# Relational graph layer: normalised gathers, basis-weighted messages, destination sums, self loop

A Trainium2 kernel in raw Bass, and a series of changes to it. Each change is traced through the code, then its result is given.

Edges are handled in groups of four 128-row tiles. For each group gpsimd gathers rows of `x` into `xg`, a ring of three, the vector and scalar engines normalise and rectify them, and the tensor engine transposes them and multiplies them by the basis weights. One-hot edge types times `w_mix` give the per-edge coefficients in `mix`, with which the scalar engine, gpsimd and the vector engine combine the bases into messages that the sync queue stores in `msgs`. A second phase walks over windows of 128 nodes: message rows come back into `seg`, one-hot matrices in `pick` sum them by matmul on top of the self-loop product, and the results go to `out`, with a branch on `compact` for other destination layouts. Every engine runs its own stream, and counting semaphores alone order the engines and the DMAs.

## The inputs

The reference program's inputs, by name, type and shape:

~~~text
x: float32 [50000, 128]
src: int32 [50000]
dst: int32 [50000]
edge_type_32: int32 [50000]
edge_weight1: float32 [50000, 1]
L0_gnn_weight: float32 [8, 128, 128]
L0_gnn_w_comp: float32 [32, 8]
L0_gnn_loop_weight: float32 [128, 128]
L0_gnn_h_bias: float32 [128]
~~~

## The kernel

This version passes the check below. Parts that the changes do not touch are left out, as marked.

~~~python
from contextlib import ExitStack
import numpy as np
import concourse.bass as bass
from concourse import mybir
ALU = mybir.AluOpType
ACT = mybir.ActivationFunctionType
F32 = mybir.dt.float32
BF16 = mybir.dt.bfloat16
F16 = mybir.dt.float16
I32 = mybir.dt.int32
AX_X = mybir.AxisListType.X
P = 128
G = 4
RING = 3
TYPES = 7
EPS = 1e-5
CHUNKS = 2
DV = 2
NRING = 4
LRING = 8
SEG_P = 96
EARLY = 4
PICKED = 3
PREP = 7
PREP_STEPS = 14
PICK_STEP = PREP + EARLY * PREP_STEPS
SEG_STEP = 44
MODE_STORE = 40
SPAN = 8
ROW_STEPS = 8
ROW_EVERY = 4
def sweep(eng, count, step, ring=RING, peel=5, first=0):
    for g in range(first, count):
        step(g, g // ring, g % ring)
def hold(eng, passed):
    eng.sem_inc(passed, 1)
def round_before(n, q, k=1, ring=RING):
    return n + (q - k) // ring
def round_after(n, q, ring=RING):
    return n + (q + 1) // ring
def beyond(g, n):
    return isinstance(g, int) and g >= n
def is_before(g, n):
    return isinstance(g, int) and g < n
def tiles_of(edges):
    return -(-edges // (P * G)) * G
def pad_node(nodes):
    return -(-nodes // P) * P
def build_layer(nc, x, src, dst_cols, dst, dst_next, type_rows, norm, weight, mix_weight, loop_weight, bias, out):
    N, D = x.shape
    NT = src.shape[1]
    NG = NT // G
    EP = NT * P
    B = weight.shape[0]
    R = mix_weight.shape[0] // G
    F = loop_weight.shape[1]
    NW = -(-N // P)
    LAST = N - (NW - 1) * P
    NGW = -(-NW // G)
    SEG = SEG_P * CHUNKS
    BINS = NGW * G + SPAN
    EARLY_ROWS = LRING * G * SEG
    DST_PAD = pad_node(N)
    NODE_ROWS = (NW + 1) * P
    DUMMY = EP + NODE_ROWS
    ROWS = DUMMY + P
    C = F + 1
# ... lines 68 to 70 left out
    msgs = nc.dram_tensor("msgs", [ROWS, C], F32, kind="Internal").ap()
    mode = nc.dram_tensor("mode", [1, 1], I32, kind="Internal").ap()
    ctx = ExitStack()
    with ctx:
        def sb(name, shape, dt=F32):
            return ctx.enter_context(nc.sbuf_tensor(name, shape, dt))
        def psum(name, shape, dt=F32):
            return ctx.enter_context(nc.psum_tensor(name, shape, dt))
        def sem(name):
            return ctx.enter_context(nc.semaphore(name))
# ... lines 81 to 130 left out
        mv = sb("mv", [P, RING, DV, 2])
        squares = sb("squares", [P, RING, G - DV])
        neg_mean = sb("neg_mean", [P, RING, G])
        std = sb("std", [P, RING, G])
        h = sb("h", [P, RING, G, D])
        hT = sb("hT", [P, RING, G, P])
        idx = sb("idx", [P, RING, G], I32)
        hotT = sb("hotT", [P, RING, P])
        rstd = sb("rstd", [P, RING, G])
        gain = sb("gain", [P, RING, G])
        mix = sb("mix", [P, RING, G, B])
        z = sb("z", [P, RING, 3, F])
        u = sb("u", [P, RING, F])
# ... lines 144 to 170 left out
        win_ps = [y_ps[free_first][:, 0:G, :], y_ps[free_first][:, G:2 * G, :],
                  y_ps[free_next][:, 0:G, :], y_ps[free_next][:, G:2 * G, :]]
        hwT_ps = [hT_ps[:, :, :], mix_ps[:, :].rearrange("p (t e) -> p t e", t=G)]
        s_iotas = sem("s_iotas")
        passed = {e: sem(f"passed_{e}") for e in ("sp", "pool", "dve")}
        s_step = sem("s_step")
        s_src = sem("s_src")
        s_types = [sem(f"s_types{q}") for q in range(2)]
        s_norm = sem("s_norm")
        s_dst = sem("s_dst")
        s_dst_c = sem("s_dst_c")
        s_consts = sem("s_consts")
        s_weights = sem("s_weights")
# ... lines 184 to 187 left out
        s_limits = sem("s_limits")
        s_below = sem("s_below")
        s_bins = sem("s_bins")
        s_hist = sem("s_hist")
        s_start = sem("s_start")
        s_table = sem("s_table")
        s_idx = sem("s_idx")
        s_gather = [sem(f"s_gather{i}") for i in range(RING * G)]
        s_bn = sem("s_bn")
        s_mean = sem("s_mean")
        s_mean_act = sem("s_mean_act")
        s_squares = sem("s_squares")
        s_hot = sem("s_hot")
# ... lines 201 to 248 left out
        X_WIN = x[0:(NW - 1) * P, :].rearrange("(w p) d -> p w d", p=P)
        OUT_WIN = out[0:(NW - 1) * P, :].rearrange("(w p) d -> p w d", p=P)
        LAST_FULL = NW - 1 - (NGW - 1) * G
        block = ctx.enter_context(nc.Block())
        @block.sync
        def _(sp):
            def load_types(c):
                if c >= 2:
                    sp.wait_ge(s_hot, (c - 1) * TYPES)
                groups = min(TYPES, NG - c * TYPES)
                for j in range(G):
                    sp.dma_start(type_bc[R * j:R * j + R, c % 2, 0:groups, :],
                                 type_rows[j:j + 1, c * TYPES:c * TYPES + groups, :].to_broadcast([R, groups, P])
                                 ).then_inc(s_types[c % 2], 16)
            sp.dma_start(src_all[:, :], src).then_inc(s_src, 16)
            load_types(0)
            sp.dma_start(norm_all[:, :], norm).then_inc(s_norm, 16)
            sp.dma_start(dst_c[:, :], dst_cols).then_inc(s_dst_c, 16)
            def store_messages(g, n, q):
                sp.wait_ge(s_msg, g * G + G)
                sp.wait_ge(s_dst_col, g + 1)
# ... lines 270 to 275 left out
            def load_node_constants():
# ... lines 277 to 281 left out
                sp.dma_start(pick[SEG_P:SEG_P + 1, :, :, CHUNKS - 1, :].rearrange("p r j n -> p (r j) n"),
                             ones[SEG_P:SEG_P + 1, :].unsqueeze(1).to_broadcast([1, NRING * G, P])).then_inc(s_loop, 16)
            def load_windows(g, q, table, done, full=G, last=0):
                windows = full + (last > 0)
                _, rows = nc.values_load_multi_w_load_instructions(
                    table[0:1, bass.ds(g * G, windows)], (mybir.EngineType.SP,), min_val=0, max_val=ROWS - SEG,
                    skip_runtime_bounds_check_because="first_row is clamped to EP - SEG or counts compacted rows")
                for j, row in enumerate(rows):
                    sp.dma_start(seg[0:SEG_P, q, j, :, :].rearrange("p c f -> p (c f)"),
                                 msgs[bass.ds(row, SEG), :].rearrange("(p c) f -> p (c f)", c=CHUNKS)
                                 ).then_inc(done, 16)
            for g in range(NG):
                store_messages(g, g // RING, g % RING)
# ... lines 295 to 305 left out
            for q in range(RING):
                sp.wait_ge(s_stored[q], 16 * len(range(q, NG, RING)))
            with sp.If(compact > 0):
                with sp.Fori(0, NW + 2) as w:
                    sp.wait_ge(c_zero, w + 1)
                    hold(sp, passed["sp"])
                    sp.dma_start(msgs[bass.ds(w * P + EP, P), :], cz[:, :]).then_inc(c_zero_st, 16)
                with sp.Fori(0, NT) as t:
                    sp.dma_start(cm[:, :], msgs[bass.ds(t * P, P), :]).then_inc(c_load, 16)
                    sp.wait_ge(c_st, t * 16 + 16)
                    hold(sp, passed["sp"])
                sp.wait_ge(n_rel, EARLY)
                for q in range(LRING):
                    sp.wait_ge(n_seg[q], 16 * G)
                    load_windows(q, q, row_tab, c_reload)
            def reload_windows(g, n, q, full=G, last=0):
                sp.wait_ge(n_res, g - (LRING - 1))
                load_windows(g, q, row_tab, n_seg[q], full, last)
            sweep(sp, NGW - 1, reload_windows, LRING, LRING, LRING)
            g = NGW - 1
            reload_windows(g, g // LRING, g % LRING, LAST_FULL, LAST)
        @block.gpsimd
        def _(pool):
            nc.gpsimd.iota(iota_i[:, :], [[1, P]], base=0, channel_multiplier=0).then_inc(s_iotas, 1)
            nc.gpsimd.iota(part_i[:, :], [[0, 1]], base=0, channel_multiplier=1).then_inc(s_iotas, 1)
            nc.gpsimd.iota(win_i[:, :], [[P, BINS]], base=0, channel_multiplier=0).then_inc(s_iotas, 1)
            pool.wait_ge(s_src, 16)
            def add_pair(t, r):
                pool.wait_ge(s_z, t + 1)
                nc.gpsimd.tensor_tensor(u[:, r, :], z[:, r, 0, :], z[:, r, 1, :], ALU.add).then_inc(s_u, 1)
            def dst_column(g, n, q):
                if not is_before(g, RING):
                    pool.wait_ge(s_stored[q], n * 16)
                nc.gpsimd.tensor_copy(msg[:, q, :, F:C], dst_c[:, bass.ds(g * G, G)].unsqueeze(2)).then_inc(s_dst_col, 1)
            def gains(g, q):
                if is_before(g, 1):
                    pool.wait_ge(s_norm, 16)
                pool.wait_ge(s_rstd, g + 1)
                if not is_before(g, RING):
                    pool.wait_ge(s_mix, g - (RING - 1))
                nc.gpsimd.tensor_tensor(gain[:, q, :], norm_all[:, bass.ds(g * G, G)], rstd[:, q, :],
                                        ALU.mult).then_inc(s_gain, 1)
            def relative(g, n, q, done, windows=G):
                r = q % NRING
                nc.gpsimd.tensor_tensor(rel[:, r, 0:windows, :], seg[0:SEG_P, q, 0:windows, :, F],
                                        win_off[0:SEG_P, bass.ds(g * G, windows)].unsqueeze(2).to_broadcast(
                                            [SEG_P, windows, CHUNKS]), ALU.subtract).then_inc(done, 1)
            def ask_x(g):
                pool.dma_start(xw[:, g, :, :], X_WIN[:, g * G:(g + 1) * G, :]).then_inc(n_x[g], 16)
            def early_windows(g):
                for w in range(EARLY):
                    if g == PREP + w * PREP_STEPS - 4:
                        ask_x(w)
                    if g == PICK_STEP - 7 + w:
                        pool.wait_ge(n_seg[w], 16 * G)
                        relative(w, 0, w, n_rel)
            def gathers(g, n, q):
                if not beyond(g, NG):
                    if not is_before(g, RING):
                        pool.wait_ge(s_gather[q * G + G - 1], n * 16)
                    nc.gpsimd.tensor_copy(idx[:, q, :], src_all[:, bass.ds(g * G, G)]).then_inc(s_idx, 1)
                    pool.wait_ge(s_idx, g + 1)
                    if not is_before(g, RING):
                        pool.wait_ge(s_relu, g * G - (RING - 1) * G)
                if g == 2:
                    gains(0, 0)
                for j in range(G):
                    if not beyond(g, NG):
                        nc.gpsimd.indirect_dma_start(
                            xg[:, q, j, :], None, x, bass.IndirectOffsetOnAxis(ap=idx[:, q, j:j + 1], axis=0)
                        ).then_inc(s_gather[q * G + j], 16)
                    if j == 2 and not is_before(g, 3):
                        gains(g - 2, (q - 2) % RING)
                    if not is_before(g, 3):
                        add_pair(g * G + (j - 3 * G), (q * G + j) % RING)
                if not is_before(g, 2):
                    if is_before(g, 3):
                        pool.wait_ge(s_dst_c, 16)
                    dst_column(g - 2, round_before(n, q, 2), (q - 2) % RING)
                early_windows(g)
            sweep(pool, NG, gathers)
            gathers(NG, NG // RING, NG % RING)
# ... lines 388 to 396 left out
            with pool.If(compact > 0):
                pool.wait_ge(c_zero_st, (NW + 2) * 16)
                with pool.Fori(0, NT) as t:
                    pool.wait_ge(c_idx, t + 1)
                    hold(pool, passed["pool"])
                    nc.gpsimd.indirect_dma_start(
                        ccur[:, :], None, msgs, bass.IndirectOffsetOnAxis(ap=cidx[:, :], axis=0)).then_inc(c_cur, 16)
                    pool.wait_ge(c_new, t + 1)
                    hold(pool, passed["pool"])
                    nc.gpsimd.indirect_dma_start(
                        msgs, bass.IndirectOffsetOnAxis(ap=cidx[:, :], axis=0), ccur[:, :], None).then_inc(c_st, 16)
                    pool.wait_ge(c_st, t * 16 + 16)
                pool.wait_ge(c_reload, LRING * G * 16)
                pool.wait_ge(n_pick, PICKED)
                for g in range(EARLY):
                    relative(g, 0, g, c_rel)
                pool.wait_ge(c_pick, PICKED)
            def store_results(g, q, full=G, last=0):
                r = q % NRING
                pool.wait_ge(n_res, g + 1)
                if full:
                    pool.dma_start(OUT_WIN[:, bass.ds(g * G, full), :], res[:, r, 0:full, :]).then_inc(n_out[r], 16)
                if last:
                    pool.dma_start(out[(NW - 1) * P:N, :], res[0:last, r, full, :]).then_inc(n_out[r], 16)
            def load_x(g, n, q, full=G, last=0):
                store_results(g - LRING, q)
                if full:
                    pool.dma_start(xw[:, q, 0:full, :], X_WIN[:, bass.ds(g * G, full), :]).then_inc(n_x[q], 16)
                if last:
                    pool.dma_start(xw[0:last, q, full, :], x[(NW - 1) * P:N, :]).then_inc(n_x[q], 16)
                window_relative(g - LAG, round_before(n, q, LAG, LRING), (q - LAG) % LRING)
            LAG = 3
            def window_relative(g, n, q, windows=G):
                pool.wait_ge(n_seg[q], n * (16 * G) + 16 * windows)
                if not is_before(g, NRING):
                    pool.wait_ge(n_pick, g - (NRING - 1))
                relative(g, n, q, n_rel, windows)
            for g in range(EARLY, LRING - LAG):
                window_relative(g, 0, g)
            sweep(pool, NGW - 1, load_x, LRING, LRING, LRING)
            last_g = NGW - 1
            load_x(last_g, last_g // LRING, last_g % LRING, LAST_FULL, LAST)
            for g in range(NGW - LRING, last_g):
                ahead = g + LRING - LAG
                if ahead < NGW:
                    window_relative(ahead, ahead // LRING, ahead % LRING, G if ahead < last_g else LAST_FULL + 1)
                store_results(g, g % NRING)
            store_results(last_g, last_g % NRING, LAST_FULL, LAST)
            for r in range(NRING):
                pool.wait_ge(n_out[r], 16 * (len(range(r, NGW, NRING)) + (r == last_g % NRING and LAST_FULL > 0)))
        @block.scalar
        def _(act):
            def scale_bases(g, q, j):
                t, r = g * G + j, (q * G + j) % RING
                if j == 0:
                    act.wait_ge(s_mix, g + 1)
                if not is_before(g, 1) or j >= RING:
                    act.wait_ge(s_a, g * (2 * G) + 2 * (j - RING + 1))
                act.wait_ge(s_y_high, t + 1)
                nc.scalar.activation(z[:, r, 2, :], y_ps[r][:, B // 2, :], ACT.Copy,
                                     scale=mix[:, q, j, B // 2:B // 2 + 1]).then_inc(s_z_high, 1)
                act.wait_ge(s_y, t + 1)
                for b in range(2):
                    ins = nc.scalar.activation(z[:, r, b, :], y_ps[r][:, b, :], ACT.Copy, scale=mix[:, q, j, b:b + 1])
                ins.then_inc(s_z, 1)
            def group_means(g, n, q):
                if not is_before(g, RING):
# ... lines 464 to 466 left out
                for j in range(DV, G):
                    act.wait_ge(s_gather[q * G + j], n * 16 + 16)
                    nc.scalar.activation(h[:, q, j, :], xg[:, q, j, :], ACT.Copy, scale=-1.0 / D,
                                         accum_out=neg_mean[:, q, j:j + 1]).then_inc(s_mean_act, 1)
# ... lines 471 to 475 left out
            def window_std(g, q):
                r = q % NRING
                act.wait_ge(n_mv, g + 1)
                nc.scalar.activation(nstd[:, r, :], nmv[:, r, :, 1], ACT.Sqrt, bias=eps_col[:, 0:1]).then_inc(n_std, 1)
            def window_relu(q, j):
                r = q % NRING
                return nc.scalar.activation(hw[:, r, j, :], xw[:, q, j, :], ACT.Relu, bias=shift[:, r, j:j + 1],
                                            scale=nrstd[:, r, j:j + 1])
# ... lines 484 to 489 left out
            def early_windows(g):
                for w in range(EARLY):
                    s = g - PREP - w * PREP_STEPS
                    if s == 9:
                        window_std(w, w)
                    if 14 <= s < 14 + G:
                        if s == 14:
                            act.wait_ge(n_shift, w + 1)
                        ins = window_relu(w, s - 14)
                        if s == 13 + G:
                            ins.then_inc(n_h, 1)
            def step(g, n, q):
                def mixing(j):
                    if not is_before(g, 1):
                        scale_bases(g - 1, (q - 1) % RING, j)
                def normalised(tiles):
                    for j in tiles:
                        nc.scalar.activation(h[:, q, j, :], xg[:, q, j, :], ACT.Relu,
                                             bias=neg_mean[:, q, j:j + 1]).then_inc(s_relu, 1)
                mixing(0)
                act.wait_ge(s_mean, g + 1)
                act.wait_ge(s_squares, (g + 1) * (G - DV))
                if not is_before(g, RING):
                    act.wait_ge(s_hT, g - (RING - 1))
                normalised(range(0, G // 2))
                if not is_before(g, RING):
                    act.wait_ge(s_rstd, g - (RING - 1))
                nc.scalar.activation(std[:, q, 0:DV], mv[:, q, :, 1], ACT.Sqrt, bias=eps_col[:, 0:1])
                nc.scalar.activation(std[:, q, DV:G], squares[:, q, :], ACT.Sqrt, bias=eps_col[:, 0:1],
                                     scale=1.0 / D).then_inc(s_std, 1)
                mixing(1)
                normalised(range(G // 2, G))
                mixing(2)
                act.wait_ge(s_hT, g + 1)
                if not is_before(g, RING):
                    act.wait_ge(s_y, g * G - (RING - 1) * G)
                nc.scalar.activation(hT[:, q, :, :], hT_ps[:, :, :], ACT.Copy).then_inc(s_hT_sb, 1)
                if not beyond(g, NG - 1):
                    group_means(g + 1, round_after(n, q), (q + 1) % RING)
                mixing(3)
                if not beyond(g, NG - 1):
                    group_squares(g + 1, (q + 1) % RING)
                early_windows(g)
# ... lines 533 to 551 left out
            scale_bases(NG - 1, (NG - 1) % RING, 3)
            def node_step(g, n, q, ahead=True):
                act.wait_ge(n_shift, g + 1)
                if not is_before(g, NRING):
                    act.wait_ge(n_hT, g - (NRING - 1))
                for j in range(G):
                    ins = window_relu(q, j)
                ins.then_inc(n_h, 1)
                if ahead:
                    window_std(g + 1, q + 1)
# ... lines 562 to 568 left out
        def _(pe):
            def count_bins(half):
                counts = y_ps[RING - 1][0:1, 0:B // 2, :].rearrange("p b f -> p (b f)")
                pe.wait_ge(s_bins, half + 1)
                for k in range(half * (SPAN // 2), (half + 1) * (SPAN // 2)):
                    nc.tensor.matmul(counts[:, 0:BINS], ones16[:, :], bin_count[:, k, :],
                                     start=k == 0, stop=k == SPAN - 1)
                if half == 1:
                    nc.tensor.matmul(counts[:, BINS:BINS + 1], ones16[:, :], bad16[:, :],
                                     start=True, stop=True).then_inc(s_hist, 1)
            pe.wait_ge(s_weights, 16 * 2)
            def products(g, q, j):
                r = (q * G + j) % RING
                if not is_before(g, 1) or j >= RING:
                    pe.wait_ge(s_a, g * (2 * G) + 2 * (j - RING + 1))
                elif j == RING - 1:
                    pe.wait_ge(s_meta, 1)
                for b0, done in ((B // 2, s_y_high), (0, s_y)):
                    nc.tensor.matmul(y_ps[r][:, b0:b0 + B // 2, :], hT[:, q, j, :],
                                     w_all[:, b0:b0 + B // 2, :], start=True, stop=True).then_inc(done, 1)
            def step(g, n, q):
                def messages(j):
                    if not is_before(g, 1):
                        if j == 0:
                            pe.wait_ge(s_hT_sb, g)
                        products(g - 1, (q - 1) % RING, j)
                messages(0)
                messages(1)
                messages(2)
                pe.wait_ge(s_hot, g + 1)
                if not is_before(g, 1):
                    pe.wait_ge(s_mix, g)
                nc.tensor.matmul(mix_ps[:, P:P + G * B], hotT[:, q, :], w_mix[:, :],
                                 start=True, stop=True).then_inc(s_mix_ps, 1)
                if is_before(g, 1):
                    count_bins(0)
                pe.wait_ge(s_relu, g * G + G)
                for j in range(G):
                    mm = nc.tensor.transpose(hT_ps[:, j, :], h[:, q, j, :], ident[:, :])
                mm.then_inc(s_hT, 1)
                messages(3)
# ... lines 610 to 613 left out
            def window_transposes(g, q):
                pe.wait_ge(n_h, g + 1)
                for j in range(G):
                    mm = nc.tensor.transpose(hwT_ps[q % 2][:, j, :], hw[:, q % NRING, j, :], ident[:, :])
                mm.then_inc(n_hT, 1)
            pe.wait_ge(s_table, 16)
            compact = pe.value_load(mode, min_val=0, max_val=1)
            pe.wait_ge(s_hT_sb, NG)
            window_transposes(0, 0)
            products(NG - 1, (NG - 1) % RING, 0)
            products(NG - 1, (NG - 1) % RING, 1)
            pe.wait_ge(s_mix, NG)
            window_transposes(1, 1)
            products(NG - 1, (NG - 1) % RING, 2)
            products(NG - 1, (NG - 1) % RING, 3)
            with pe.If(compact > 0):
                pe.wait_ge(n_hT_sb, 2)
                with pe.Fori(0, NT) as t:
                    pe.wait_ge(c_dst, t + 1)
                    nc.tensor.transpose(hT_ps[:, 0, :], cdst[:, :], ident[:, :]).then_inc(c_row, 1)
                    pe.wait_ge(c_step, t * 7 + 1)
                    nc.tensor.matmul(mix_ps[:, 0:F], ceq[:, :], cm[:, 0:F], start=True, stop=True).then_inc(c_sum, 1)
                pe.wait_ge(c_pick, PICKED)
            def window_sums(g, q, windows=G):
                r = q % NRING
                pe.wait_ge(n_hT_sb, g + 1)
                pe.wait_ge(n_pick, g + 1)
                if not is_before(g, NRING):
                    pe.wait_ge(n_res, g - (NRING - 1))
                else:
                    pe.wait_ge(s_a, 2 * (NT - 2 + g // 2))
                for j in range(windows):
                    y = win_ps[r][:, j, :]
                    nc.tensor.matmul(y, hwT[:, r, j, :], w_loop[:, :], start=True, stop=False)
                    nc.tensor.matmul(y, pick[:, r, j, 0, :][0:SEG_P], seg[0:SEG_P, q, j, 0, 0:F],
                                     start=False, stop=False)
                    mm = nc.tensor.matmul(y, pick[:, r, j, 1, :][0:SEG_P + 1], seg[0:SEG_P + 1, q, j, 1, 0:F],
                                          start=False, stop=True)
                mm.then_inc(n_y, 1)
            def node_step(g, n, q):
                pe.wait_ge(n_hT_sb, g - 1)
                window_transposes(g, q)
                window_sums(g - 1, (q - 1) % LRING)
            pe.wait_ge(s_loop, 16 * 3)
            window_sums(0, 0)
            sweep(pe, NGW, node_step, LRING, LRING, 2)
            g = NGW - 1
            window_sums(g, g % LRING, LAST_FULL + 1)
        @block.vector
        def _(dve):
            nc.vector.memset(ones[:, :], 1.0)
            nc.vector.memset(eps_col[:, :], EPS).then_inc(s_consts, 1)
# ... lines 666 to 670 left out
            nc.vector.tensor_copy(win_off[:, :], win_i[:, :])
            nc.vector.tensor_scalar(kind_i[:, :], part_i[:, :], R - 1, None, ALU.bitwise_and).then_inc(s_step, 1)
            dve.wait_ge(s_step, 1)
            nc.vector.tensor_scalar(ident[:, :], iota_n[:, :], part_f[:, 0:1], None, ALU.is_equal)
            nc.vector.tensor_scalar(below[:, :], iota_n[:, :], part_f[:, 0:1], None, ALU.is_lt)
            nc.vector.tensor_copy(kind_f[:, :], kind_i[:, :])
            nc.vector.tensor_scalar(bin_n[:, :], win_off[:, :], 1.0 / P, None, ALU.mult).then_inc(s_step, 1)
            def bin_limits():
                dve.wait_ge(s_dst, 32)
                nc.vector.tensor_copy(dst_f[:, :], dst_i[:, :]).then_inc(s_floats, 1)
                nc.vector.tensor_copy(next_f[:, :], next_i[:, :])
                nc.vector.tensor_scalar(first_bin[:, :], dst_i[:, 0:1], P.bit_length() - 1, None,
                                        ALU.logical_shift_right).then_inc(s_step, 1)
                dve.wait_ge(s_step, 3)
                nc.vector.tensor_copy(first_binf[:, :], first_bin[:, :]).then_inc(s_step, 1)
                dve.wait_ge(s_step, 4)
                nc.vector.tensor_scalar(bins[:, :], iota_n[:, 0:SPAN], first_binf[:, 0:1], None, ALU.add).then_inc(s_step, 1)
                dve.wait_ge(s_step, 5)
                nc.vector.tensor_scalar(limits[:, :], bins[:, :], float(P), P - 0.5, ALU.mult,
                                        ALU.add).then_inc(s_limits, 1)
# ... lines 691 to 696 left out
            def bin_counts(half):
                lo, hi = half * (SPAN // 2), (half + 1) * (SPAN // 2)
                dve.wait_ge(s_below, hi)
                if half == 0:
                    nc.vector.tensor_scalar(in_bin[:, 0:1], below_sum[:, 0:1], 0.5, NT / 2, ALU.mult, ALU.add)
                else:
                    nc.vector.tensor_scalar(bad[:, 1:2], below_sum[:, SPAN - 1:SPAN], NT - 0.5, None,
                                            ALU.is_lt).then_inc(s_step, 1)
                lo1 = max(lo, 1)
                nc.vector.tensor_tensor(in_bin[:, lo1:hi], below_sum[:, lo1:hi], below_sum[:, lo1 - 1:hi - 1],
                                        ALU.subtract).then_inc(s_share, 1)
                dve.wait_ge(s_share, 2 * half + 1)
                nc.vector.tensor_scalar(in_bin[:, lo1:hi], in_bin[:, lo1:hi], 0.5, None, ALU.mult).then_inc(s_share, 1)
                if half == 1:
                    dve.wait_ge(s_step, 8)
                    nc.vector.tensor_tensor(bad16[:, :], bad[:, 0:1], bad[:, 1:2], ALU.max)
                dve.wait_ge(s_share, 2 * half + 2)
                for k in range(lo, hi):
                    ins = nc.vector.tensor_scalar(bin_count[:, k, :], bin_n[:, :], bins[:, k:k + 1], in_bin[:, k:k + 1],
                                                  ALU.is_equal, ALU.mult)
                ins.then_inc(s_bins, 1)
            def copy_hist():
                dve.wait_ge(s_hist, 1)
                nc.vector.tensor_copy(hist[:, :], y_ps[RING - 1][0:1, 0:B // 2, :].rearrange("p b f -> p (b f)")[
                    :, 0:BINS + 1]).then_inc(s_meta, 1)
            def row_step(k):
                if k == 0:
                    dve.wait_ge(s_meta, 1)
                    nc.vector.tensor_tensor_scan(upto[:, :], ones_row[:, :], hist[:, 0:BINS], 0.0, ALU.mult, ALU.add)
                elif k == 1:
                    nc.vector.tensor_scalar(node_row[:, :], win_off[0:1, :], float(EP), None, ALU.add)
                    nc.vector.tensor_scalar(big[:, :], hist[:, 0:BINS], float(SEG), None, ALU.is_gt).then_inc(s_step, 1)
                elif k == 2:
                    dve.wait_ge(s_step, 9)
                    nc.vector.tensor_reduce(mode_f[:, 0:1], big[:, :], AX_X, ALU.max)
                elif k == 3:
                    nc.vector.tensor_tensor(start[:, :], upto[:, :], hist[:, 0:BINS], ALU.subtract).then_inc(s_step, 1)
                elif k == 4:
                    dve.wait_ge(s_step, 10)
                    nc.vector.tensor_tensor(mode_f[:, 1:2], mode_f[:, 0:1], hist[:, BINS:BINS + 1], ALU.add)
                    nc.vector.tensor_scalar(start_c[:, :], start[:, :], float(EP - SEG), None,
                                            ALU.min).then_inc(s_step, 1)
                elif k == 5:
                    dve.wait_ge(s_step, 11)
                    nc.vector.tensor_scalar(mode_f[:, 2:3], mode_f[:, 1:2], 0.5, None, ALU.is_gt)
                    nc.vector.tensor_scalar(early_tab[:, :], start[:, 0:LRING * G], float(EARLY_ROWS - SEG), None, ALU.min)
                elif k == 6:
                    nc.vector.tensor_tensor(upto[:, :], node_row[:, :], start_c[:, :], ALU.subtract).then_inc(s_step, 1)
                else:
                    dve.wait_ge(s_step, 12)
                    nc.vector.tensor_copy(mode_i[:, :], mode_f[:, 2:3])
                    nc.vector.scalar_tensor_tensor(out=row_tab[:, :], in0=upto[:, :], scalar=mode_f[0:1, 2:3],
                                                   in1=start_c[:, :], op0=ALU.mult, op1=ALU.add).then_inc(s_start, 1)
            def add(acc, r, c, base, first):
                return nc.vector.scalar_tensor_tensor(out=acc, in0=y_ps[r][:, base, :], scalar=c[:, base:base + 1],
                                                      in1=first, op0=ALU.mult, op1=ALU.add)
# ... lines 753 to 773 left out
            def message(g, n, q, j):
                r = (q * G + j) % RING
                if j == 0 and not is_before(g, RING):
                    dve.wait_ge(s_stored[q], n * 16)
                dve.wait_ge(s_a, g * (2 * G) + 2 * j + 2)
                nc.vector.tensor_tensor(msg[:, q, j, 0:F], sum_a[:, r, :], sum_b[:, r, :], ALU.add).then_inc(s_msg, 1)
            def tile_slot(g, n, q, j, more):
                now = not is_before(g, 1) and not beyond(g, NG + 1)
                p = g - 1, round_before(n, q), (q - 1) % RING
                b = p if j else (g - 2, round_before(n, q, 2), (q - 2) % RING)
                bj = (j - 1) % G
                past = not is_before(g, 1 if j else 2)
                an, aq = round_after(n, q), (q + 1) % RING
                if now:
                    sum_high(p[0], p[2], j, 5)
                if past:
                    sum_low(b[0], b[2], bj, 2)
                if now:
                    sum_high(p[0], p[2], j, 6)
                if past:
                    sum_low(b[0], b[2], bj, 3)
                if more:
                    dve.wait_ge(s_gather[aq * G + j], an * 16 + 16)
                    if j == 0 and not is_before(g, RING - 1):
                        dve.wait_ge(s_bn, g * (2 * DV) - (RING - 2) * (2 * DV))
                        dve.wait_ge(s_std, g - (RING - 2))
                        dve.wait_ge(s_relu, g * G - (RING - 2) * G)
                    nc.vector.bn_stats(stats[:, aq, j, :], xg[:, aq, j, :]).then_inc(s_bn, 1)
                if now:
                    sum_high(p[0], p[2], j, 7)
                if more:
                    dve.wait_ge(s_bn, g * (2 * DV) + (2 * DV + 2 * j + 1))
                if past:
                    message(*b, bj)
                if more:
                    nc.vector.bn_aggr(mv[:, aq, j, :], stats[:, aq, j, :]).then_inc(s_bn, 1)
            def one_hot(g, q):
                if not is_before(g, RING):
                    dve.wait_ge(s_mix_ps, g - (RING - 1))
                if g % TYPES == 0:
                    dve.wait_ge(s_types[g // TYPES % 2], 16 * G * (g // TYPES // 2 + 1))
                nc.vector.tensor_scalar(hotT[:, q, :], type_bc[:, g // TYPES % 2, g % TYPES, :], kind_f[:, 0:1], None,
                                        ALU.is_equal).then_inc(s_hot, 1)
            def means(g, q):
                dve.wait_ge(s_bn, g * (2 * DV) + 2 * DV)
                nc.vector.tensor_scalar(neg_mean[:, q, 0:DV], mv[:, q, :, 0], -1.0, None, ALU.mult).then_inc(s_mean, 1)
            def picks(r, first, windows):
                shape = [SEG_P, (windows - first) * CHUNKS, P]
                return nc.vector.tensor_tensor(
# ... lines 823 to 825 left out
                    ALU.is_equal)
            def window_stats(g, n, q, tiles, x_loads=1):
                r = q % NRING
                if 0 in tiles:
                    dve.wait_ge(n_x[q], n * 16 + 16 * x_loads)
                for j in tiles:
                    nc.vector.bn_stats(nstats[:, r, j, :], xw[:, q, j, :]).then_inc(n_bn, 1)
            def window_rows(g, q, first=0, windows=G):
                r = q % NRING
                if not is_before(g, NRING):
                    dve.wait_ge(n_y, g - (NRING - 1))
                dve.wait_ge(n_rel, g + 1)
                return picks(r, first, windows)
            def window_means(g, q):
                r = q % NRING
                dve.wait_ge(n_bn, g * G + G)
                for j in range(G):
                    ins = nc.vector.bn_aggr(nmv[:, r, j, :], nstats[:, r, j, :])
                ins.then_inc(n_mv, 1)
            def window_rstd(g, q):
                r = q % NRING
                dve.wait_ge(n_std, g + 1)
                nc.vector.reciprocal(nrstd[:, r, :], nstd[:, r, :]).then_inc(n_rstd, 1)
            def window_shift(g, q):
                r = q % NRING
                dve.wait_ge(n_rstd, g + 1)
                nc.vector.scalar_tensor_tensor(out=shift[:, r, :], in0=nmv[:, r, :, 0], scalar=-1.0,
                                               in1=nrstd[:, r, :], op0=ALU.mult, op1=ALU.mult).then_inc(n_shift, 1)
            def early_windows(g):
                k, odd = (g - PREP) // 2, (g - PREP) % 2
                w, o = k // (PREP_STEPS // 2), k % (PREP_STEPS // 2)
                if not odd and 0 <= w < EARLY:
                    if o < G:
                        window_stats(w, 0, w, range(o, o + 1))
                    elif o == G:
                        window_means(w, w)
                    elif o == G + 1:
                        window_rstd(w, w)
                    else:
                        window_shift(w, w)
                w, j = (g - PICK_STEP) // (2 * G), (g - PICK_STEP) % (2 * G) // 2
                if not odd and 0 <= w < PICKED:
                    ins = window_rows(w, w, j, j + 1)
                    if j == G - 1:
                        ins.then_inc(n_pick, 1)
            def step(g, n, q):
                more, here = not beyond(g, NG - 1), not beyond(g, NG)
                tile_slot(g, n, q, 0, more)
                tile_slot(g, n, q, 1, more)
                if here:
                    dve.wait_ge(s_std, g + 1)
                    if not is_before(g, RING):
                        dve.wait_ge(s_gain, g - (RING - 1))
                    nc.vector.reciprocal(rstd[:, q, :], std[:, q, :]).then_inc(s_rstd, 1)
                if more:
                    means(g + 1, (q + 1) % RING)
                tile_slot(g, n, q, 2, False)
                if here:
                    dve.wait_ge(s_gain, g + 1)
                    dve.wait_ge(s_mix_ps, g + 1)
                    nc.vector.tensor_tensor(mix[:, q, :, :],
                                            mix_ps[:, P:P + G * B].rearrange("p (t b) -> p t b", t=G),
                                            gain[:, q, :].unsqueeze(2).to_broadcast([P, G, B]),
                                            ALU.mult).then_inc(s_mix, 1)
                tile_slot(g, n, q, 3, False)
                if more:
                    one_hot(g + 1, (q + 1) % RING)
                early_windows(g)
                if g % ROW_EVERY == 0 and 0 < g <= ROW_STEPS * ROW_EVERY:
                    row_step(g // ROW_EVERY - 1)
            bin_limits()
            check_order()
            bin_counts(0)
            for j in range(DV):
                dve.wait_ge(s_gather[j], 16)
                nc.vector.bn_stats(stats[:, 0, j, :], xg[:, 0, j, :]).then_inc(s_bn, 1)
                dve.wait_ge(s_bn, 2 * j + 1)
                nc.vector.bn_aggr(mv[:, 0, j, :], stats[:, 0, j, :]).then_inc(s_bn, 1)
            one_hot(0, 0)
            means(0, 0)
            bin_counts(1)
            step(0, 0, 0)
            copy_hist()
            sweep(dve, NG - 1, step, first=1)
            step(NG - 1, (NG - 1) // RING, (NG - 1) % RING)
# ... lines 911 to 917 left out
            with dve.If(compact > 0):
                nc.vector.memset(cz[:, 0:F], 0.0)
                nc.vector.tensor_scalar(cz[:, F:C], part_f[:, :], -float(P), None, ALU.add).then_inc(c_own, 1)
                with dve.Fori(0, NW + 2) as w:
                    dve.wait_ge(c_own, w + 1)
                    nc.vector.tensor_scalar(cz[:, F:C], cz[:, F:C], float(P), None, ALU.add).then_inc(c_own, 1)
                    dve.wait_ge(c_own, w + 2)
                    nc.vector.tensor_copy(cc[:, 7:8], cz[:, F:C]).then_inc(c_zero, 1)
                    dve.wait_ge(c_zero_st, w * 16 + 16)
                    hold(dve, passed["dve"])
                with dve.Fori(0, NT) as t:
                    tile_dst = cm[:, F:C]
                    dve.wait_ge(c_load, t * 16 + 16)
                    nc.vector.tensor_scalar(cdst[:, :], ones[:, :], tile_dst, None, ALU.mult).then_inc(c_dst, 1)
                    dve.wait_ge(c_row, t + 1)
                    nc.vector.tensor_scalar(ceq[:, :], hT_ps[:, 0, :], tile_dst, None, ALU.is_equal).then_inc(c_step, 1)
                    nc.vector.tensor_scalar(cc[:, 1:2], tile_dst, N - 0.5, None, ALU.is_gt).then_inc(c_step, 1)
                    nc.vector.scalar_tensor_tensor(out=cc[:, 3:4], in0=part_f[:, :], scalar=float(DUMMY - EP),
# ... lines 936 to 983 left out
def kernel(**inputs):
# ... lines 985 to 988 left out
    def give(name, a):
        arrays[name] = np.ascontiguousarray(a)
        args.append(nc.dram_tensor(name, arrays[name].shape, mybir.dt.from_np(arrays[name].dtype),
                                   kind="ExternalInput").ap())
    N = inputs["x"].shape[0]
    tiles = tiles_of(inputs["src"].shape[0])
    def edge_row(name, pad):
        a = inputs[name].reshape(-1)
        rows = np.full((P * tiles,), pad, a.dtype)
        rows[0:a.shape[0]] = a
        return rows
    def group_cols(name, pad):
        return edge_row(name, pad).reshape(tiles // G, P, G).transpose(1, 0, 2).reshape(P, tiles)
# ... lines 1002 to 1005 left out
    R, B = w_comp.shape
# ... lines 1007 to 1020 left out
    args.append(nc.dram_tensor("out", inputs["x"].shape, F32, kind="ExternalOutput").ap())
# ... lines 1022 to 1025 left out
~~~

## The check

Each version is built for the chip and then run in the instruction-level simulator with its race detector on. The run must end, and the outputs must be finite and agree with the reference within bounds. A version can fail by a data race (a PSUM bank conflict among them), a semaphore race, a deadlock, NaN or inf, wrong values, a read of memory that it has not written, or a refusal by the build. The simulator fills memory that was never written with NaN and refuses most reads of bytes that still belong to an earlier tile.

## Change 1, to the kernel above

This one passes the check and is taken as given; a later change starts from it.

~~~diff
--- before.py
+++ after.py
@@ -579,13 +579,17 @@
             pe.wait_ge(s_weights, 16 * 2)
             def products(g, q, j):
                 r = (q * G + j) % RING
-                if not is_before(g, 1) or j >= RING:
+                reused = not is_before(g, 1) or j >= RING
+                if reused:
+                    pe.wait_ge(s_b, g * (3 * G) + 3 * (j - RING + 1))
+                nc.tensor.matmul(y_ps[r][:, B // 2:B, :], hT[:, q, j, :], w_all[:, B // 2:B, :],
+                                 start=True, stop=True).then_inc(s_y_high, 1)
+                if reused:
                     pe.wait_ge(s_a, g * (2 * G) + 2 * (j - RING + 1))
                 elif j == RING - 1:
                     pe.wait_ge(s_meta, 1)
-                for b0, done in ((B // 2, s_y_high), (0, s_y)):
-                    nc.tensor.matmul(y_ps[r][:, b0:b0 + B // 2, :], hT[:, q, j, :],
-                                     w_all[:, b0:b0 + B // 2, :], start=True, stop=True).then_inc(done, 1)
+                nc.tensor.matmul(y_ps[r][:, 0:B // 2, :], hT[:, q, j, :], w_all[:, 0:B // 2, :],
+                                 start=True, stop=True).then_inc(s_y, 1)
             def step(g, n, q):
                 def messages(j):
                     if not is_before(g, 1):
~~~

## Change 2, on top of change 1

~~~diff
--- before.py
+++ after.py
@@ -15,6 +15,7 @@
 TYPES = 7
 EPS = 1e-5
 CHUNKS = 2
+FIRST = 8
 DV = 2
 NRING = 4
 LRING = 8
@@ -174,6 +175,7 @@
         s_iotas = sem("s_iotas")
         passed = {e: sem(f"passed_{e}") for e in ("sp", "pool", "dve")}
         s_step = sem("s_step")
+        s_src_first = sem("s_src_first")
         s_src = sem("s_src")
         s_types = [sem(f"s_types{q}") for q in range(2)]
         s_norm = sem("s_norm")
@@ -260,7 +262,8 @@
                     sp.dma_start(type_bc[R * j:R * j + R, c % 2, 0:groups, :],
                                  type_rows[j:j + 1, c * TYPES:c * TYPES + groups, :].to_broadcast([R, groups, P])
                                  ).then_inc(s_types[c % 2], 16)
-            sp.dma_start(src_all[:, :], src).then_inc(s_src, 16)
+            sp.dma_start(src_all[:, 0:FIRST], src[:, 0:FIRST]).then_inc(s_src_first, 16)
+            sp.dma_start(src_all[:, FIRST:NT], src[:, FIRST:NT]).then_inc(s_src, 16)
             load_types(0)
             sp.dma_start(norm_all[:, :], norm).then_inc(s_norm, 16)
             sp.dma_start(dst_c[:, :], dst_cols).then_inc(s_dst_c, 16)
@@ -318,18 +321,30 @@
                 for q in range(LRING):
                     sp.wait_ge(n_seg[q], 16 * G)
                     load_windows(q, q, row_tab, c_reload)
+            def store_results(g, q, full=G, last=0):
+                r = q % NRING
+                sp.wait_ge(n_res, g + 1)
+                if full:
+                    sp.dma_start(OUT_WIN[:, bass.ds(g * G, full), :], res[:, r, 0:full, :]).then_inc(n_out[r], 16)
+                if last:
+                    sp.dma_start(out[(NW - 1) * P:N, :], res[0:last, r, full, :]).then_inc(n_out[r], 16)
             def reload_windows(g, n, q, full=G, last=0):
-                sp.wait_ge(n_res, g - (LRING - 1))
+                store_results(g - LRING, q)
                 load_windows(g, q, row_tab, n_seg[q], full, last)
             sweep(sp, NGW - 1, reload_windows, LRING, LRING, LRING)
-            g = NGW - 1
-            reload_windows(g, g // LRING, g % LRING, LAST_FULL, LAST)
+            last_g = NGW - 1
+            reload_windows(last_g, last_g // LRING, last_g % LRING, LAST_FULL, LAST)
+            for g in range(NGW - LRING, last_g):
+                store_results(g, g % NRING)
+            store_results(last_g, last_g % NRING, LAST_FULL, LAST)
+            for r in range(NRING):
+                sp.wait_ge(n_out[r], 16 * (len(range(r, NGW, NRING)) + (r == last_g % NRING and LAST_FULL > 0)))
         @block.gpsimd
         def _(pool):
             nc.gpsimd.iota(iota_i[:, :], [[1, P]], base=0, channel_multiplier=0).then_inc(s_iotas, 1)
             nc.gpsimd.iota(part_i[:, :], [[0, 1]], base=0, channel_multiplier=1).then_inc(s_iotas, 1)
             nc.gpsimd.iota(win_i[:, :], [[P, BINS]], base=0, channel_multiplier=0).then_inc(s_iotas, 1)
-            pool.wait_ge(s_src, 16)
+            pool.wait_ge(s_src_first, 16)
             def add_pair(t, r):
                 pool.wait_ge(s_z, t + 1)
                 nc.gpsimd.tensor_tensor(u[:, r, :], z[:, r, 0, :], z[:, r, 1, :], ALU.add).then_inc(s_u, 1)
@@ -361,6 +376,8 @@
                         relative(w, 0, w, n_rel)
             def gathers(g, n, q):
                 if not beyond(g, NG):
+                    if g == FIRST // G:
+                        pool.wait_ge(s_src, 16)
                     if not is_before(g, RING):
                         pool.wait_ge(s_gather[q * G + G - 1], n * 16)
                     nc.gpsimd.tensor_copy(idx[:, q, :], src_all[:, bass.ds(g * G, G)]).then_inc(s_idx, 1)
@@ -370,13 +387,17 @@
                 if g == 2:
                     gains(0, 0)
                 for j in range(G):
+                    if g == 2 and j == G - 1:
+                        add_pair(0, 0)
                     if not beyond(g, NG):
                         nc.gpsimd.indirect_dma_start(
                             xg[:, q, j, :], None, x, bass.IndirectOffsetOnAxis(ap=idx[:, q, j:j + 1], axis=0)
                         ).then_inc(s_gather[q * G + j], 16)
                     if j == 2 and not is_before(g, 3):
                         gains(g - 2, (q - 2) % RING)
-                    if not is_before(g, 3):
+                    if g == 3 and j < G - 1:
+                        add_pair(j + 1, (j + 1) % RING)
+                    if not is_before(g, 4):
                         add_pair(g * G + (j - 3 * G), (q * G + j) % RING)
                 if not is_before(g, 2):
                     if is_before(g, 3):
@@ -411,15 +432,8 @@
                 for g in range(EARLY):
                     relative(g, 0, g, c_rel)
                 pool.wait_ge(c_pick, PICKED)
-            def store_results(g, q, full=G, last=0):
-                r = q % NRING
-                pool.wait_ge(n_res, g + 1)
-                if full:
-                    pool.dma_start(OUT_WIN[:, bass.ds(g * G, full), :], res[:, r, 0:full, :]).then_inc(n_out[r], 16)
-                if last:
-                    pool.dma_start(out[(NW - 1) * P:N, :], res[0:last, r, full, :]).then_inc(n_out[r], 16)
             def load_x(g, n, q, full=G, last=0):
-                store_results(g - LRING, q)
+                pool.wait_ge(n_res, g - LRING + 1)
                 if full:
                     pool.dma_start(xw[:, q, 0:full, :], X_WIN[:, bass.ds(g * G, full), :]).then_inc(n_x[q], 16)
                 if last:
@@ -440,10 +454,6 @@
                 ahead = g + LRING - LAG
                 if ahead < NGW:
                     window_relative(ahead, ahead // LRING, ahead % LRING, G if ahead < last_g else LAST_FULL + 1)
-                store_results(g, g % NRING)
-            store_results(last_g, last_g % NRING, LAST_FULL, LAST)
-            for r in range(NRING):
-                pool.wait_ge(n_out[r], 16 * (len(range(r, NGW, NRING)) + (r == last_g % NRING and LAST_FULL > 0)))
         @block.scalar
         def _(act):
             def scale_bases(g, q, j):
~~~

The change splits the `src_all` load at column `FIRST`, moves `store_results` from gpsimd to the sync queue, and issues the first `add_pair` calls earlier. Two things are to be checked: whether the waits on `s_src_first` and `s_src` cover every column of `src_all` before it is copied, and whether the moved stores and `add_pair(0, 0)` leave all waits on `n_res`, `n_out` and `s_z` satisfiable.

The first DMA fills columns 0 to 7 of `src_all` and raises `s_src_first`; the second fills the rest and raises `s_src`. gpsimd's copy into `idx` for group g reads columns 4g to 4g+3. Groups 0 and 1 stay within 0 to 7, behind the opening wait. Group 2 equals `FIRST // G` and waits for `s_src` ahead of its copy; later copies follow in the same stream. Every column is covered.

`store_results(g - LRING, q)` waits for `n_res` at `g - 7`, the count `reload_windows` already used, and `load_x` keeps that count too. Reloads store groups 0 to `NGW - 9`, the tail stores the last eight after every load is issued, and the final `n_out` counts include the second store of the last group.

`add_pair(0, 0)` needs `scale_bases(0, 0, 0)`, first in the scalar `step(1)`. That needs `s_mix` 1, fed by `gains(0, 0)` issued just before, and the products of tile 0. The withheld gather of tile 3 is wanted only later, in `group_means(2)`. Tiles 1 to 3 follow at `g == 3`, so all waits are met.

Verdict: it passes the check.

Result: the version passed the check.

## Change 3, on top of change 2

~~~diff
--- before.py
+++ after.py
@@ -344,7 +344,7 @@
             nc.gpsimd.iota(iota_i[:, :], [[1, P]], base=0, channel_multiplier=0).then_inc(s_iotas, 1)
             nc.gpsimd.iota(part_i[:, :], [[0, 1]], base=0, channel_multiplier=1).then_inc(s_iotas, 1)
             nc.gpsimd.iota(win_i[:, :], [[P, BINS]], base=0, channel_multiplier=0).then_inc(s_iotas, 1)
-            pool.wait_ge(s_src_first, 16)
+            pool.wait_ge(s_src, 16)
             def add_pair(t, r):
                 pool.wait_ge(s_z, t + 1)
                 nc.gpsimd.tensor_tensor(u[:, r, :], z[:, r, 0, :], z[:, r, 1, :], ALU.add).then_inc(s_u, 1)
~~~

The change makes gpsimd's opening wait use `s_src` in place of `s_src_first`. Two things are to be checked: whether the copies of `src_all[:, 0:FIRST]` into `idx` are ordered after the DMA that writes those columns, and whether the copies of the columns from `FIRST` on are ordered after the DMA that increments `s_src`.

SP issues both loads of `src_all` on its own queue, columns `0:FIRST` first, and each spans 128 partitions on both sides. The Trainium skill (DMA: Bandwidth & Descriptors) says that such a shape is split over k = 16 engines, and that each engine's semaphore increment is a strongly ordered write that lands only after every earlier write from that engine. With k = 16 the sequencer adds no increments of its own, so `s_src` at 16 means that all sixteen engines have posted theirs.

Each of those engines had its share of the first load earlier in its ring. Its increment for the second load therefore follows its data of columns 0 to 7, and the copies of groups 0 and 1, behind `pool.wait_ge(s_src, 16)`, read landed bytes. Nothing needs to await `s_src_first`.

Columns from `FIRST` on belong to the load that raises `s_src` itself. The opening wait precedes every copy into `idx`, and the wait at `g == FIRST // G` is already met when it is reached. Both ranges are ordered.

Verdict: it passes the check.

Result: the version passed the check.

## Change 4, to the kernel above

~~~diff
--- before.py
+++ after.py
@@ -656,7 +656,7 @@
                 window_sums(g - 1, (q - 1) % LRING)
             pe.wait_ge(s_loop, 16 * 3)
             window_sums(0, 0)
-            sweep(pe, NGW, node_step, LRING, LRING, 2)
+            sweep(pe, NGW, node_step, LRING, LRING, EARLY)
             g = NGW - 1
             window_sums(g, g % LRING, LAST_FULL + 1)
         @block.vector
@@ -851,23 +851,23 @@
                 dve.wait_ge(n_rstd, g + 1)
                 nc.vector.scalar_tensor_tensor(out=shift[:, r, :], in0=nmv[:, r, :, 0], scalar=-1.0,
                                                in1=nrstd[:, r, :], op0=ALU.mult, op1=ALU.mult).then_inc(n_shift, 1)
-            def early_windows(g):
-                k, odd = (g - PREP) // 2, (g - PREP) % 2
-                w, o = k // (PREP_STEPS // 2), k % (PREP_STEPS // 2)
-                if not odd and 0 <= w < EARLY:
-                    if o < G:
-                        window_stats(w, 0, w, range(o, o + 1))
-                    elif o == G:
-                        window_means(w, w)
-                    elif o == G + 1:
-                        window_rstd(w, w)
-                    else:
-                        window_shift(w, w)
-                w, j = (g - PICK_STEP) // (2 * G), (g - PICK_STEP) % (2 * G) // 2
-                if not odd and 0 <= w < PICKED:
-                    ins = window_rows(w, w, j, j + 1)
-                    if j == G - 1:
-                        ins.then_inc(n_pick, 1)
+            def early_windows(s):
+                if 0 <= s < EARLY * G:
+                    window_stats(s // G, 0, s // G, range(s % G, s % G + 1))
+                elif s in (8, 9):
+                    window_means(s - 8, s - 8)
+                elif s in (13, 15):
+                    window_rstd((s - 13) // 2, (s - 13) // 2)
+                elif s in (14, 16):
+                    window_shift((s - 14) // 2, (s - 14) // 2)
+                elif s == PREP - 4:
+                    window_rows(0, 0, 0, G // 2)
+                elif s == PREP - 3:
+                    window_rows(0, 0, G // 2, G).then_inc(n_pick, 1)
+                elif s == PREP - 1:
+                    window_rows(1, 1, 0, G // 2)
+                elif s == PREP:
+                    window_rows(1, 1, G // 2, G).then_inc(n_pick, 1)
             def step(g, n, q):
                 more, here = not beyond(g, NG - 1), not beyond(g, NG)
                 tile_slot(g, n, q, 0, more)
~~~

The change starts the tensor engine's `node_step` sweep at `EARLY` in place of 2 and gives the vector engine's `early_windows` a new schedule in earlier steps. Two things are to be checked: whether gpsimd can satisfy the `n_x` and `n_rel` waits at their new places, and whether every window still gets its statistics, picks, `window_transposes` and `window_sums` exactly once, with matching semaphore counts.

The vector engine calls `early_windows(g)` near the end of each `step`. With the new schedule `s` = 0 already enters `window_stats(0, 0, 0, range(0, 1))`, which waits for `n_x[0]` at 16. gpsimd issues that load in `ask_x(0)`, when `g == PREP + w * PREP_STEPS - 4`, which is 3, at the end of `gathers` for group 3.

On the way there, at `j == 2`, gpsimd runs `gains(1, 1)`, which waits for `s_rstd` at 2. The vector engine raises it to 1 in step 0 and to 2 only by the reciprocal of step 1. So step 0 waits for `n_x[0]`, the load waits behind `gains(1, 1)`, and that waits for step 1. The tensor engine is held as well: `products(0, 0, 2)` needs `s_meta`, raised by `copy_hist` after step 0.

Coverage is broken too. The test `0 <= s < EARLY * G` swallows every later branch except `s` = 16, and starting the sweep at 4 skips transposes of windows 2 and 3 and sums of 1 and 2. None of that is reached, because the vector engine never leaves step 0.

Verdict: it deadlocks.

Result: the version deadlocked.

~~~text
DeadlockException: Deadlock detected!
simulate(): machine quiescent with 33 timeline(s) still parked — deadlock:
  core 0 I-13018: parked on DeviceAcquire { device: Engine { engine: PE, component: WAIT_STAGE }, role: OTHER, parts: DeviceParts { mask: 65535, mode: 0 } }
  core 0 I-13018: parked on SemWait { wait: SyncWait { sync_type: semaphore, id: 116, ant_name: Some("s_meta"), wait_mode: sem_ge_imm, wait_value: Some(1), wait_reg: None }, receive_overhead_ns: 29 }
  core 0 I-13019: parked on DeviceAcquire { device: Engine { engine: PE, component: WAIT_STAGE }, role: OTHER, parts: DeviceParts { mask: 65535, mode: 0 } }
  core 0 I-13021: parked on DeviceAcquire { device: Engine { engine: PE, component: WAIT_STAGE }, role: OTHER, parts: DeviceParts { mask: 65535, mode: 0 } }
[cut]
~~~

## Change 5, on top of change 2

~~~diff
--- before.py
+++ after.py
@@ -387,17 +387,13 @@
                 if g == 2:
                     gains(0, 0)
                 for j in range(G):
-                    if g == 2 and j == G - 1:
-                        add_pair(0, 0)
                     if not beyond(g, NG):
                         nc.gpsimd.indirect_dma_start(
                             xg[:, q, j, :], None, x, bass.IndirectOffsetOnAxis(ap=idx[:, q, j:j + 1], axis=0)
                         ).then_inc(s_gather[q * G + j], 16)
                     if j == 2 and not is_before(g, 3):
                         gains(g - 2, (q - 2) % RING)
-                    if g == 3 and j < G - 1:
-                        add_pair(j + 1, (j + 1) % RING)
-                    if not is_before(g, 4):
+                    if not is_before(g, 3):
                         add_pair(g * G + (j - 3 * G), (q * G + j) % RING)
                 if not is_before(g, 2):
                     if is_before(g, 3):
~~~

The change removes the special `add_pair` calls at groups 2 and 3 and makes the general call apply from group 3 on. Two things are to be checked: whether each tile still gets exactly one `add_pair`, in order and with the slot of `z` and `u` that belongs to it, and whether the later `s_u` increment for tile 0 leaves no cycle of waits.

At `g == 3` the general call passes `g * G + (j - 3 * G)`, which is `j`, so tiles 0 to 3 come there, one per `j`, and tiles 4 to 7 at `g == 4`. The slot is `(q * G + j) % RING`; with `q` = 0 it is `j % 3`, equal to the tile number modulo 3 by which `scale_bases` fills `z`. Each `add_pair` raises `s_u` once, in tile order.

gpsimd reaches tile 0 after `s_relu` at 4, the full relu of group 0, and `s_z` at 1. The latter comes from `scale_bases(0, 0, 0)`, first in the scalar `step(1)`. It needs `s_mix` 1 from vector step 0, fed by `gains(0, 0)` in `gathers(2)`, and the products of tile 0.

`sum_low` for tile 0 is called in slot 1 of vector step 1, so nothing that waits there can hold back its own `add_pair`. `gains(1, 1)` at `j == 2`, which needs `s_rstd` from step 1, stands behind the pairs of tiles 0 and 1. The order leaves no circle.

Verdict: it passes the check.

Result: the version passed the check.
